# A change to a kernel

A Trainium2 kernel in Tile for eight cores. Each change is traced through the code before it is run; then its result is given, and at the end why.

## The inputs

From the reference program:

~~~python
kernel_name = 'mk_adj_resnorm_d1_adj_r2_dffa20'
_drawn_inputs = setup_float32
def setup_float32(seed: int=0):
    np.random.seed(seed)
    _w = jnp.asarray
    def _rec_inputs():
        import jax
        import jax.numpy as jnp
        _gk = jax.random.key(0)
        x = -0.0002928 + 1 * jax.random.normal(jax.random.fold_in(_gk, 1), (8192, 128), jnp.float32)
        _w = (1.0 + jnp.arange(8192, dtype=jnp.float32)) ** (-0.5)
        _w = _w / _w.mean()
        _pij = jnp.clip(0.000976562 * _w[:, None] * _w[None, :], 0.0, 1.0)
        _a = jax.random.uniform(jax.random.fold_in(_gk, 2), (8192, 8192)) < _pij
        _a = jnp.logical_or(_a, jnp.eye(8192, dtype=bool))
        _af = _a.astype(jnp.float32)
        _af = _af * jax.random.uniform(jax.random.fold_in(_gk, 3), (8192, 8192), jnp.float32, 0.05, 6.10351e-05)
        adj = _af
        return (x, adj)
    x, adj = _rec_inputs()
    def _L0_gnn_setup():
        import jax, jax.numpy as jnp
        import numpy as np
        N_NODES = 8192
        D_FEAT = 128
        key = jax.random.key(0)
        k1, k2, k3, k4 = jax.random.split(key, 4)
        X = jax.random.normal(k1, (N_NODES, D_FEAT), dtype=jnp.float32)
        A_hat = jax.random.uniform(k2, (N_NODES, N_NODES), dtype=jnp.float32) / N_NODES
        w = jax.random.uniform(k3, (N_NODES,), dtype=jnp.float32)
        W_agg = jax.random.normal(k4, (D_FEAT, D_FEAT), dtype=jnp.float32) / np.sqrt(D_FEAT)
        return {'X': X, 'A_hat': A_hat, 'w': w, 'W_agg': W_agg}
    _L0_gnn_all = _L0_gnn_setup()
    _L0_gnn_in = {k: v for k, v in _L0_gnn_all.items() if k in ('w', 'W_agg')}
    del _L0_gnn_all
    return {'x': x, 'adj': adj, 'L0_gnn_w': _L0_gnn_in['w'], 'L0_gnn_W_agg': _L0_gnn_in['W_agg']}
def setup_float32(seed=0):
    import zlib
    import numpy as np
    out = dict(_drawn_inputs(seed))
    spreads = {}
    factors = {}
    for name, (base, spread) in spreads.items():
        noise = np.random.default_rng([zlib.crc32(name.encode()), seed]).standard_normal(out[name].shape)
        drawn = base * np.exp(spread * noise) if base else spread * noise
        out[name] = jnp.asarray(drawn.astype(out[name].dtype))
    for name, factor in factors.items():
        out[name] = (out[name] * factor).astype(out[name].dtype)
    return out
def setup_inputs():
    return {k: jnp.asarray(v).astype(jnp.bfloat16) for k, v in setup_float32(0).items()}
~~~

## The kernel

This version passes the check below.

~~~python
import concourse.bass as bass
import concourse.tile as tile
from concourse import mybir
from concourse.libnrt import (
    PhysicalAddress,
    get_dma_mask_from_physical,
    logical_to_physical_core_id,
)
FP32 = mybir.dt.float32
BF16 = mybir.dt.bfloat16
ALU = mybir.AluOpType
ACTF = mybir.ActivationFunctionType
N_CORES = 8
N = 8192
D = 128
ROWS = N // N_CORES
CHUNKS = (256, 256, 256, 128, 64, 64)
EPS = 1e-5
def input_shard_spec():
    return {
        "adj": (("core_a", "core_b", "hbm"), None),
        "L0_gnn_w": (("core_a", "core_b", "hbm"),),
    }
def rank0_route(arm):
    lead = arm.logical - arm.logical % N_CORES
    target = logical_to_physical_core_id(lead, arm.node_id_4, trn_type="TRN2")
    mask = get_dma_mask_from_physical(arm.pa.phys, target)
    return PhysicalAddress.from_phys(target), mask
def kernel(tc: tile.TileContext, ins: dict, outs: list) -> None:
    nc = tc.nc
    x, adj, w, wagg = ins["x"], ins["adj"], ins["L0_gnn_w"], ins["L0_gnn_W_agg"]
    out = outs[0]
    pid = nc.partition_id()
    is0 = pid == 0
    with (
        tc.sbuf_pool(name="const", bufs=1) as cpool,
        tc.sbuf_pool(name="araw", bufs=10) as apool,
        tc.sbuf_pool(name="work", bufs=2) as work,
        tc.sbuf_pool(name="tp", bufs=2) as tpool,
        tc.psum_pool(name="pagg", bufs=2) as pagg,
        tc.psum_pool(name="pout", bufs=2) as pout,
    ):
        x_sb = cpool.tile([128, 64, D], BF16, name="x_sb")
        nc.sync.dma_start(x_sb[:], x[:, :].rearrange("(p t) f -> p t f", p=128))
        w_sb = cpool.tile([D, D], BF16, name="w_sb")
        nc.scalar.dma_start(w_sb[:], wagg[:, :])
        s_bc = cpool.tile([128, ROWS], BF16, name="s_bc")
        nc.scalar.dma_start(s_bc[:], w[:].unsqueeze(0).to_broadcast([128, ROWS]))
        s_f = cpool.tile([128, ROWS], FP32, name="s_f")
        nc.scalar.activation(s_f[:], s_bc[:], ACTF.Sigmoid)
        eps_sb = cpool.tile([128, 1], FP32, name="eps_sb")
        nc.gpsimd.memset(eps_sb[:], EPS)
        x2s = []
        off = 0
        for c, n in enumerate(CHUNKS):
            p = min(n, 128)
            k = n // p
            xo = cpool.tile([p, k, D], BF16, name=f"xo{c}")
            nc.scalar.dma_start(
                xo[:], x[bass.ds(pid * ROWS + off, n), :].rearrange("(p k) f -> p k f", p=p)
            )
            wo = cpool.tile([p, k], BF16, name=f"wo{c}")
            nc.scalar.dma_start(wo[:], w[off : off + n].rearrange("(p k) -> p k", p=p))
            so = cpool.tile([p, k], FP32, name=f"so{c}")
            nc.scalar.activation(so[:], wo[:], ACTF.Sigmoid)
            nc.gpsimd.tensor_scalar(so[:], so[:], -1.0, 2.0, ALU.mult, ALU.add)
            x2 = cpool.tile([p, k, D], FP32, name=f"x2{c}")
            for j in range(k):
                nc.gpsimd.tensor_scalar(x2[:, j], xo[:, j], so[:, j : j + 1], None, ALU.mult)
            x2s.append(x2)
            off += n
        ys = []
        off = 0
        for c, n in enumerate(CHUNKS):
            g = n // 32
            t_sb = tpool.tile([128, g, 32, 32, 2], BF16, name="t_sb", tag=f"t{n}")
            for i in range(g):
                a_sb = apool.tile([128, 2048], BF16, name="a_sb")
                r0 = off + 32 * i
                nc.sync.dma_start(
                    a_sb[:],
                    adj[r0 : r0 + 32, :].rearrange("c (q m) -> q c m", q=4),
                )
                src = a_sb[:].bitcast(FP32).rearrange("p (r b) -> p b r", r=32)
                dst = t_sb[:, i].rearrange("p b c e -> p (b c e)").bitcast(FP32)
                nc.vector.transpose(dst.rearrange("p (b c) -> p b c", b=32), src)
            ps = pagg.tile([128, n], FP32, name="ps")
            for t in range(64):
                b, e = t // 2, t % 2
                nc.tensor.matmul(
                    ps[:],
                    lhsT=x_sb[:, t],
                    rhs=t_sb[:, :, b, :, e],
                    start=(t == 0),
                    stop=(t == 63),
                )
            p = min(n, 128)
            k = n // p
            ag = work.tile([128, n], BF16, name="ag")
            nc.vector.tensor_tensor(ag[:], ps[:], s_f[:, off : off + n], ALU.mult)
            po = pout.tile([p, k, D], FP32, name="po")
            agv = ag[:].rearrange("f (p k) -> f k p", k=k)
            for j in range(k):
                nc.tensor.matmul(po[:, j], lhsT=agv[:, j], rhs=w_sb[:], start=True, stop=True)
            y = work.tile([p, k, D], FP32, name="y")
            nc.vector.scalar_tensor_tensor(y[:], po[:], 0.0, x2s[c][:], ALU.max, ALU.add)
            st = work.tile([p, k, 6], FP32, name="st")
            mv = work.tile([p, k, 2], FP32, name="mv")
            for j in range(k):
                nc.vector.bn_stats(st[:, j], y[:, j])
                nc.vector.bn_aggr(mv[:, j], st[:, j])
            rs = work.tile([p, k], FP32, name="rs")
            nc.scalar.activation(rs[:], mv[:, :, 1], ACTF.Sqrt, bias=eps_sb[:p])
            nc.vector.reciprocal(rs[:], rs[:])
            yo = cpool.tile([p, k, D], BF16, name=f"yo{c}")
            for j in range(k):
                nc.vector.tensor_scalar(
                    yo[:, j], y[:, j], mv[:, j, 0:1], rs[:, j : j + 1], ALU.subtract, ALU.mult
                )
            ys.append(yo)
            off += n
        recvs = []
        for c, n in enumerate(CHUNKS):
            p = min(n, 128)
            k = n // p
            recvs.append(cpool.tile([p, N_CORES, k, D], BF16, name=f"recv{c}"))
        with tc.collective(
            replica_groups=[list(range(N_CORES))],
            shared_outs=[r[:] for r in recvs],
            sems=len(CHUNKS),
        ) as cc:
            off = 0
            for c, n in enumerate(CHUNKS):
                p = min(n, 128)
                for arm in tc.SwitchCoreId([mybir.EngineType.Pool], n=512):
                    rank = arm.logical % N_CORES
                    pa, mask = rank0_route(arm)
                    cc.remote_dma(
                        recvs[c][:, rank],
                        ys[c][:],
                        remote_sem=cc.sems[c],
                        pid=pa.pnc,
                        routing_id=pa.rid,
                        dma_engine_mask=mask,
                    )
                    if rank == 0:
                        total = 0
                        lead = arm.logical
                        for r in range(N_CORES):
                            src = logical_to_physical_core_id(lead + r, arm.node_id_4, trn_type="TRN2")
                            total += get_dma_mask_from_physical(src, arm.pa.phys).bit_count()
                        cc.wait_inc(cc.sems[c], total, acquire=[recvs[c][:]])
                dst = out[:, :].rearrange("(r i) f -> r i f", r=N_CORES)[:, off : off + n]
                nc.sync.dma_start(
                    dst.rearrange("r (p k) f -> p r k f", p=p), recvs[c][:], cond=is0
                )
                off += n
~~~

## The check

Each version is built for the chip and then run in the instruction-level simulator with its race detector on. The run must end, and the outputs must be finite and agree with the reference within bounds. A version can fail by a data race, a semaphore race, a deadlock, NaN or inf, wrong values, a read of memory that it has not written, or a refusal by the build. The simulator fills memory that was never written with NaN and refuses most reads of bytes that still belong to an earlier tile. Tile gives a tile its slot at its first write; tiles of one tag take their slots in the order in which the code first writes them, while other ready work may be reordered; a deadlock over slots is found when the kernel is built. The race detector takes semaphore waits and drains, with what follows from them, as order. Queue order serves between TensorE's matmuls and transposes, except in the row-tile case below; on another engine it does not order a compute instruction's write after an earlier compute instruction's read, whatever the distance. It also counts as data races, when nothing orders them, two engines on one PSUM bank and 32-partition quadrant, reads included; two matmuls from different row tiles of one tiling mode into one bank and quadrant; and two Pool instructions in which different Q7 cores both read or both write the same 16 partitions, the cores being counted from each operand's start partition. A wait on an engine's compute instruction covers its earlier compute instructions. Most reads of SBUF or PSUM bytes last written under another tensor's name are refused, padding included.

## Change 1, to the kernel above

~~~diff
--- before.py
+++ after.py
@@ -10,148 +10,370 @@
 BF16 = mybir.dt.bfloat16
 ALU = mybir.AluOpType
 ACTF = mybir.ActivationFunctionType
+ENG = mybir.EngineType
 N_CORES = 8
 N = 8192
 D = 128
-ROWS = N // N_CORES
-CHUNKS = (256, 256, 256, 128, 64, 64)
+HALF = N // 2
+PAIR_ROWS = 2048
 EPS = 1e-5
+class Chunk:
+    def __init__(self, name, off, n):
+        self.name, self.off, self.n = name, off, n
+        self.own, self.p = n // 2, n // 4
+class Direct:
+    def __init__(self, name, off, n):
+        self.name, self.off, self.n, self.k = name, off, n, n // 32
+SHARED = [Chunk("a0", 0, 512), Chunk("a1", 512, 512), Chunk("a2", 1024, 512), Chunk("b", 1536, 384)]
+DIRECT = [Direct("d0", 1920, 96), Direct("d1", 2016, 32)]
+D_OFF = DIRECT[0].off
+D_ROWS = PAIR_ROWS - D_OFF
 def input_shard_spec():
-    return {
-        "adj": (("core_a", "core_b", "hbm"), None),
-        "L0_gnn_w": (("core_a", "core_b", "hbm"),),
-    }
-def rank0_route(arm):
+    return {"adj": (("core_a", "core_b"), "hbm")}
+def route(arm, rank):
     lead = arm.logical - arm.logical % N_CORES
-    target = logical_to_physical_core_id(lead, arm.node_id_4, trn_type="TRN2")
+    target = logical_to_physical_core_id(lead + rank, arm.node_id_4, trn_type="TRN2")
     mask = get_dma_mask_from_physical(arm.pa.phys, target)
     return PhysicalAddress.from_phys(target), mask
+def arrivals(arm, ranks):
+    lead = arm.logical - arm.logical % N_CORES
+    total = 0
+    for r in ranks:
+        src = logical_to_physical_core_id(lead + r, arm.node_id_4, trn_type="TRN2")
+        total += get_dma_mask_from_physical(src, arm.pa.phys).bit_count()
+    return total
 def kernel(tc: tile.TileContext, ins: dict, outs: list) -> None:
     nc = tc.nc
-    x, adj, w, wagg = ins["x"], ins["adj"], ins["L0_gnn_w"], ins["L0_gnn_W_agg"]
-    out = outs[0]
-    pid = nc.partition_id()
-    is0 = pid == 0
     with (
         tc.sbuf_pool(name="const", bufs=1) as cpool,
-        tc.sbuf_pool(name="araw", bufs=10) as apool,
-        tc.sbuf_pool(name="work", bufs=2) as work,
-        tc.sbuf_pool(name="tp", bufs=2) as tpool,
-        tc.psum_pool(name="pagg", bufs=2) as pagg,
+        tc.sbuf_pool(name="araw", bufs=20) as apool,
+        tc.sbuf_pool(name="work", bufs=3) as work,
+        tc.sbuf_pool(name="tp", bufs=3) as tpool,
+        tc.psum_pool(name="pagg", bufs=3) as pagg,
         tc.psum_pool(name="pout", bufs=2) as pout,
+        tc.psum_pool(name="psig", bufs=1) as psig,
     ):
-        x_sb = cpool.tile([128, 64, D], BF16, name="x_sb")
-        nc.sync.dma_start(x_sb[:], x[:, :].rearrange("(p t) f -> p t f", p=128))
-        w_sb = cpool.tile([D, D], BF16, name="w_sb")
-        nc.scalar.dma_start(w_sb[:], wagg[:, :])
-        s_bc = cpool.tile([128, ROWS], BF16, name="s_bc")
-        nc.scalar.dma_start(s_bc[:], w[:].unsqueeze(0).to_broadcast([128, ROWS]))
-        s_f = cpool.tile([128, ROWS], FP32, name="s_f")
-        nc.scalar.activation(s_f[:], s_bc[:], ACTF.Sigmoid)
-        eps_sb = cpool.tile([128, 1], FP32, name="eps_sb")
+        part = {
+            c.name: cpool.tile([128, c.own], BF16, name=f"part_{c.name}") for c in SHARED
+        }
+        recv = {
+            c.name: cpool.tile([c.p, N_CORES, 2, D], BF16, name=f"recv_{c.name}") for c in SHARED
+        }
+        for d in DIRECT:
+            recv[d.name] = cpool.tile([128, N_CORES, d.n], BF16, name=f"recv_{d.name}")
+            nc.vector.memset(recv[d.name][:], 0.0)
+        shared = [t[:] for t in part.values()] + [t[:] for t in recv.values()]
+        with (
+            tc.collective(
+                replica_groups=[list(range(N_CORES))],
+                shared_outs=shared,
+                sems=2 * len(SHARED) + len(DIRECT),
+            ) as cc,
+            tc.manual_schedule(
+                engines={ENG.DVE, ENG.PE, ENG.Activation, ENG.SP, ENG.Pool}
+            ),
+        ):
+            Body(tc, cc, ins, outs[0], part, recv, cpool, apool, work, tpool, pagg, pout, psig).run()
+class Body:
+    def __init__(self, tc, cc, ins, out, part, recv, cpool, apool, work, tpool, pagg, pout, psig):
+        self.tc, self.nc, self.cc = tc, tc.nc, cc
+        self.ins, self.out, self.part, self.recv = ins, out, part, recv
+        self.cpool, self.apool, self.work, self.tpool = cpool, apool, work, tpool
+        self.pagg, self.pout, self.psig = pagg, pout, psig
+        names = [c.name for c in SHARED]
+        self.xsem = {n: cc.sems[i] for i, n in enumerate(names)}
+        gathered = names + [d.name for d in DIRECT]
+        self.gsem = {n: cc.sems[len(names) + i] for i, n in enumerate(gathered)}
+        self.hooks = []
+        self.y, self.mv, self.rs = {}, {}, {}
+    def setup(self):
+        nc, cpool = self.nc, self.cpool
+        x, w, wagg = self.ins["x"], self.ins["L0_gnn_w"], self.ins["L0_gnn_W_agg"]
+        pid = nc.partition_id()
+        h = pid & 1
+        pair = nc.s_assert_within(pid >> 1, 0, 3)
+        self.h, self.is0 = h, pid == 0
+        self.x_sb = [cpool.tile([128, 16, D], BF16, name=f"x_sb{m}") for m in range(2)]
+        x_half = x[bass.ds(h * HALF, HALF), :].rearrange("(q m r u) f -> m q r (u f)", q=4, m=2, r=32)
+        for m in range(2):
+            nc.scalar.dma_start(self.x_sb[m][:], x_half[m])
+        x2row = x[:, :].rearrange("(q k) f -> q (k f)", k=2)
+        w2row = w[:].rearrange("(q k) -> q k", k=2)
+        base = pair * (PAIR_ROWS // 2) + h
+        na = SHARED[0].p * 3
+        w_row = cpool.tile([1, D_ROWS], BF16, name="w_row")
+        nc.gpsimd.dma_start(
+            w_row[:], w[bass.ds(pair * PAIR_ROWS + D_OFF, D_ROWS)].unsqueeze(0)
+        )
+        b = SHARED[3]
+        wo_a = cpool.tile([128, 3, 2], BF16, name="wo_a")
+        wo_b = cpool.tile([b.p, 1, 2], BF16, name="wo_b")
+        wo_d = {d.name: cpool.tile([128, d.k], BF16, name=f"wo_{d.name}") for d in DIRECT}
+        xo_a = cpool.tile([128, 3, 2 * D], BF16, name="xo_a")
+        xo_b = cpool.tile([b.p, 1, 2 * D], BF16, name="xo_b")
+        xo_d = {d.name: cpool.tile([128, d.k, D], BF16, name=f"xo_{d.name}") for d in DIRECT}
+        w_sb = self.w_sb = cpool.tile([D, D], BF16, name="w_sb")
+        with nc.allow_non_contiguous_dma(reason="per-row scalars"):
+            nc.gpsimd.dma_start(
+                wo_a[:], w2row[bass.ds(base, na, step=2)].rearrange("(s p) k -> p s k", s=3)
+            )
+            nc.gpsimd.dma_start(wo_b[:, 0], w2row[bass.ds(base + b.off // 2, b.p, step=2)])
+            for d in DIRECT:
+                nc.gpsimd.dma_start(
+                    wo_d[d.name][:],
+                    bass.AP(tensor=w, offset=d.off, ap=[[PAIR_ROWS, 4], [d.k, 32], [1, d.k]]),
+                )
+        nc.gpsimd.dma_start(w_sb[:], wagg[:, :])
+        nc.gpsimd.dma_start(
+            xo_a[:], x2row[bass.ds(base, na, step=2)].rearrange("(s p) c -> p s c", s=3)
+        )
+        nc.gpsimd.dma_start(xo_b[:, 0], x2row[bass.ds(base + b.off // 2, b.p, step=2)])
+        for d in DIRECT:
+            nc.gpsimd.dma_start(
+                xo_d[d.name][:],
+                bass.AP(
+                    tensor=x, offset=d.off * D, ap=[[PAIR_ROWS * D, 4], [d.k * D, 32], [1, d.k * D]]
+                ),
+            )
+        eps_sb = self.eps_sb = cpool.tile([128, 1], FP32, name="eps_sb")
         nc.gpsimd.memset(eps_sb[:], EPS)
-        x2s = []
-        off = 0
-        for c, n in enumerate(CHUNKS):
-            p = min(n, 128)
-            k = n // p
-            xo = cpool.tile([p, k, D], BF16, name=f"xo{c}")
-            nc.scalar.dma_start(
-                xo[:], x[bass.ds(pid * ROWS + off, n), :].rearrange("(p k) f -> p k f", p=p)
-            )
-            wo = cpool.tile([p, k], BF16, name=f"wo{c}")
-            nc.scalar.dma_start(wo[:], w[off : off + n].rearrange("(p k) -> p k", p=p))
-            so = cpool.tile([p, k], FP32, name=f"so{c}")
-            nc.scalar.activation(so[:], wo[:], ACTF.Sigmoid)
-            nc.gpsimd.tensor_scalar(so[:], so[:], -1.0, 2.0, ALU.mult, ALU.add)
-            x2 = cpool.tile([p, k, D], FP32, name=f"x2{c}")
-            for j in range(k):
-                nc.gpsimd.tensor_scalar(x2[:, j], xo[:, j], so[:, j : j + 1], None, ALU.mult)
-            x2s.append(x2)
-            off += n
-        ys = []
-        off = 0
-        for c, n in enumerate(CHUNKS):
-            g = n // 32
-            t_sb = tpool.tile([128, g, 32, 32, 2], BF16, name="t_sb", tag=f"t{n}")
+        ones = cpool.tile([1, 128], BF16, name="ones")
+        nc.gpsimd.memset(ones[:], 1.0)
+        sg_a = cpool.tile([128, 3, 2], FP32, name="sg_a")
+        sg_b = cpool.tile([b.p, 1, 2], FP32, name="sg_b")
+        nc.scalar.activation(sg_a[:], wo_a[:], ACTF.Sigmoid)
+        nc.scalar.activation(sg_b[:], wo_b[:], ACTF.Sigmoid)
+        sn_a = cpool.tile([128, 3, 2], FP32, name="sn_a")
+        sn_b = cpool.tile([b.p, 1, 2], FP32, name="sn_b")
+        nc.scalar.activation(sn_a[:], wo_a[:], ACTF.Sigmoid, scale=-1.0)
+        nc.scalar.activation(sn_b[:], wo_b[:], ACTF.Sigmoid, scale=-1.0)
+        sn_d = {d.name: cpool.tile([128, d.k], FP32, name=f"sn_{d.name}") for d in DIRECT}
+        for d in DIRECT:
+            nc.scalar.activation(sn_d[d.name][:], wo_d[d.name][:], ACTF.Sigmoid, scale=-1.0)
+        pw = self.psig.tile([128, D_ROWS], FP32, name="pw")
+        nc.tensor.matmul(pw[:], lhsT=ones[:], rhs=w_row[:], start=True, stop=True)
+        self.s_bc = cpool.tile([128, D_ROWS], FP32, name="s_bc")
+        nc.scalar.activation(self.s_bc[:], pw[:], ACTF.Sigmoid)
+        warm = cpool.tile([128, 1], FP32, name="warm")
+        nc.scalar.activation(warm[:], eps_sb[:], ACTF.Sqrt)
+        self.sg, self.x2 = {}, {}
+        for i, c in enumerate(SHARED):
+            if c is b:
+                xo, sn, self.sg[c.name] = xo_b[:, 0], sn_b[:, 0], sg_b[:, 0]
+            else:
+                xo, sn, self.sg[c.name] = xo_a[:, i], sn_a[:, i], sg_a[:, i]
+            self.keep(c.name, c.p, 2, xo.rearrange("p (k f) -> p k f", k=2), sn)
+        for d in DIRECT:
+            self.keep(d.name, 128, d.k, xo_d[d.name][:], sn_d[d.name][:])
+        self.yo = {c.name: self.cpool.tile([c.p, 2, D], BF16, name=f"yo_{c.name}") for c in SHARED}
+        for d in DIRECT:
+            self.yo[d.name] = self.cpool.tile([128, d.k, D], BF16, name=f"yo_{d.name}")
+    def keep(self, name, p, k, xo, sn):
+        nc = self.nc
+        nc.gpsimd.tensor_scalar(sn, sn, 1.0, None, ALU.add)
+        x2 = self.cpool.tile([p, k, D], FP32, name=f"x2_{name}")
+        for j in range(k):
+            nc.gpsimd.tensor_scalar(x2[:, j], xo[:, j], sn[:, j : j + 1], None, ALU.mult)
+        self.x2[name] = x2
+    def swap(self, c, agp):
+        for arm in self.tc.SwitchCoreId([ENG.Pool], n=512):
+            rank = arm.logical % N_CORES
+            pa, mask = route(arm, rank ^ 1)
+            self.cc.remote_dma(
+                self.part[c.name][:], agp[:, 1 - rank % 2],
+                remote_sem=self.xsem[c.name],
+                pid=pa.pnc, routing_id=pa.rid, dma_engine_mask=mask,
+            )
+            self.cc.wait_inc(
+                self.xsem[c.name], arrivals(arm, [rank ^ 1]), acquire=[self.part[c.name][:]]
+            )
+    def gather(self, name, src):
+        dst = self.recv[name]
+        for arm in self.tc.SwitchCoreId([ENG.Pool], n=512):
+            rank = arm.logical % N_CORES
+            pa, mask = route(arm, 0)
+            self.cc.remote_dma(
+                dst[:, rank], src,
+                remote_sem=self.gsem[name],
+                pid=pa.pnc, routing_id=pa.rid, dma_engine_mask=mask,
+            )
+            if rank == 0:
+                self.cc.wait_inc(
+                    self.gsem[name], arrivals(arm, range(N_CORES)), acquire=[dst[:]]
+                )
+    def load(self, src, cols):
+        raw = self.apool.tile([128, cols], BF16, name="raw", tag=f"raw{cols}",
+                              bufs=20 if cols == 1024 else 2)
+        self.nc.sync.dma_start(raw[:], src)
+        return raw
+    def transpose(self, dst, raw, ms):
+        pairs = raw[:].bitcast(FP32).rearrange("p (m r b) -> p m b r", m=ms, r=32)
+        flat = dst.rearrange("p t c e -> p (t c e)").bitcast(FP32)
+        self.nc.vector.transpose(flat.rearrange("p (m b c) -> p m b c", m=ms, b=8), pairs)
+    def unit(self, off, n, pieces=1):
+        nc, g = self.nc, n // 32
+        adj = self.ins["adj"]
+        nt, cols = 32 // pieces, 1024 // pieces
+        ps = self.pagg.tile([128, 128], FP32, name="ps")
+        for m in range(pieces):
+            t_sb = self.tpool.tile([128, g, nt // 2, 32, 2], BF16, name="t_sb",
+                                   tag=f"t{g}_{pieces}", bufs=3 if g == 4 else pieces)
             for i in range(g):
-                a_sb = apool.tile([128, 2048], BF16, name="a_sb")
-                r0 = off + 32 * i
-                nc.sync.dma_start(
-                    a_sb[:],
-                    adj[r0 : r0 + 32, :].rearrange("c (q m) -> q c m", q=4),
+                src = adj[off + 32 * i : off + 32 * i + 32, :].rearrange("c (q m) -> q c m", q=4)
+                raw = self.load(src[:, :, m * cols : (m + 1) * cols], cols)
+                self.transpose(t_sb[:, i], raw, 2 // pieces)
+                self.groups += 1.0 / pieces
+                self.run_hooks()
+            for tt in range(nt):
+                t = m * nt + tt
+                nc.tensor.matmul(
+                    ps[:, :n], lhsT=self.x_sb[t // 16][:, t % 16],
+                    rhs=t_sb[:, :, tt // 2, :, tt % 2],
+                    start=(t == 0), stop=(t == 31),
                 )
-                src = a_sb[:].bitcast(FP32).rearrange("p (r b) -> p b r", r=32)
-                dst = t_sb[:, i].rearrange("p b c e -> p (b c e)").bitcast(FP32)
-                nc.vector.transpose(dst.rearrange("p (b c) -> p b c", b=32), src)
-            ps = pagg.tile([128, n], FP32, name="ps")
-            for t in range(64):
-                b, e = t // 2, t % 2
+        return ps
+    def run_hooks(self):
+        while self.hooks and self.hooks[0][0] <= self.groups:
+            self.hooks.pop(0)[1]()
+    def at(self, lag, fn):
+        self.hooks.append((self.groups + lag, fn))
+        self.hooks.sort(key=lambda e: e[0])
+    def project(self, c, agp):
+        nc, p = self.nc, c.p
+        po = self.pout.tile([128, 2, D], FP32, name="po")
+        for k in range(2):
+            mine = agp[:, bass.ds(self.h, 1), :].rearrange("f o (p k) -> f (o k) p", k=2)[:, k]
+            nc.tensor.matmul(po[:p, k], lhsT=mine, rhs=self.w_sb[:], start=True, stop=False)
+            other = self.part[c.name][:].rearrange("f (p k) -> f k p", k=2)[:, k]
+            nc.tensor.matmul(po[:p, k], lhsT=other, rhs=self.w_sb[:], start=False, stop=True)
+        z = self.work.tile([128, 2, D], FP32, name="z")
+        for k in range(2):
+            nc.scalar.activation(
+                z[:p, k], po[:p, k], ACTF.Relu, scale=self.sg[c.name][:, k : k + 1]
+            )
+        self.y[c.name] = z
+    def stats(self, name, p, k):
+        nc = self.nc
+        y = self.y[name]
+        st = self.work.tile([128, 3, 6], FP32, name="st")
+        mv = self.work.tile([128, 3, 2], FP32, name="mv")
+        rs = self.work.tile([128, 3], FP32, name="rs")
+        for j in range(k):
+            nc.vector.bn_stats(st[:p, j], y[:p, j])
+        for j in range(k):
+            nc.vector.bn_aggr(mv[:p, j], st[:p, j])
+        nc.scalar.activation(rs[:p, :k], mv[:p, :k, 1], ACTF.Sqrt, bias=self.eps_sb[:p])
+        self.mv[name], self.rs[name] = mv, rs
+    def shared_stats(self, c):
+        z = self.y[c.name]
+        self.nc.vector.tensor_tensor(z[: c.p], z[: c.p], self.x2[c.name][:], ALU.add)
+        self.stats(c.name, c.p, 2)
+    def normalise(self, name, p, k):
+        nc = self.nc
+        mv, rs, y = self.mv[name], self.rs[name], self.y[name]
+        nb = self.work.tile([128, 3], FP32, name="nb")
+        nc.vector.reciprocal(rs[:p, :k], rs[:p, :k])
+        nc.vector.scalar_tensor_tensor(
+            nb[:p, :k], mv[:p, :k, 0], -1.0, rs[:p, :k], ALU.mult, ALU.mult
+        )
+        for j in range(k):
+            nc.scalar.activation(
+                self.yo[name][:, j], y[:p, j], ACTF.Identity,
+                bias=nb[:p, j : j + 1], scale=rs[:p, j : j + 1],
+            )
+    def shared_finish(self, c):
+        self.normalise(c.name, c.p, 2)
+        self.gather(c.name, self.yo[c.name][:])
+    def shared_chunk(self, c, lags):
+        agp = self.work.tile([128, 2, c.own], BF16, name="agp", tag=f"agp{c.n}", bufs=2)
+        for s in range(c.n // 128):
+            ps = self.unit(c.off + 128 * s, 128)
+            self.nc.scalar.copy(
+                agp[:, :, 64 * s : 64 * s + 64].rearrange("f h (p k) -> f p h k", k=2),
+                ps[:].rearrange("f (p h k) -> f p h k", h=2, k=2),
+            )
+        self.swap(c, agp)
+        self.last_agp = agp
+        for lag, fn in zip(
+            lags,
+            (lambda: self.project(c, agp), lambda: self.shared_stats(c), lambda: self.shared_finish(c)),
+        ):
+            self.at(lag, fn)
+    def direct_evac(self, d, ps):
+        ag = self.work.tile([128, d.n], BF16, name=f"ag_{d.name}", bufs=1)
+        o = d.off - D_OFF
+        self.nc.vector.tensor_tensor(
+            ag[:], ps[:, : d.n], self.s_bc[:, o : o + d.n], ALU.mult
+        )
+        self.gather(d.name, ag[:])
+    def direct_project(self, d):
+        nc = self.nc
+        po = self.pout.tile([128, d.k, D], FP32, name=f"po_{d.name}", bufs=1)
+        for b in range(d.k):
+            for hh in range(2):
+                lhsT = self.recv[d.name][:].rearrange("f (q h) (i k) -> f h k q i", h=2, k=d.k)
                 nc.tensor.matmul(
-                    ps[:],
-                    lhsT=x_sb[:, t],
-                    rhs=t_sb[:, :, b, :, e],
-                    start=(t == 0),
-                    stop=(t == 63),
+                    po[:, b], lhsT=lhsT[:, hh, b], rhs=self.w_sb[:],
+                    start=(hh == 0), stop=(hh == 1),
                 )
-            p = min(n, 128)
-            k = n // p
-            ag = work.tile([128, n], BF16, name="ag")
-            nc.vector.tensor_tensor(ag[:], ps[:], s_f[:, off : off + n], ALU.mult)
-            po = pout.tile([p, k, D], FP32, name="po")
-            agv = ag[:].rearrange("f (p k) -> f k p", k=k)
-            for j in range(k):
-                nc.tensor.matmul(po[:, j], lhsT=agv[:, j], rhs=w_sb[:], start=True, stop=True)
-            y = work.tile([p, k, D], FP32, name="y")
-            nc.vector.scalar_tensor_tensor(y[:], po[:], 0.0, x2s[c][:], ALU.max, ALU.add)
-            st = work.tile([p, k, 6], FP32, name="st")
-            mv = work.tile([p, k, 2], FP32, name="mv")
-            for j in range(k):
-                nc.vector.bn_stats(st[:, j], y[:, j])
-                nc.vector.bn_aggr(mv[:, j], st[:, j])
-            rs = work.tile([p, k], FP32, name="rs")
-            nc.scalar.activation(rs[:], mv[:, :, 1], ACTF.Sqrt, bias=eps_sb[:p])
-            nc.vector.reciprocal(rs[:], rs[:])
-            yo = cpool.tile([p, k, D], BF16, name=f"yo{c}")
-            for j in range(k):
-                nc.vector.tensor_scalar(
-                    yo[:, j], y[:, j], mv[:, j, 0:1], rs[:, j : j + 1], ALU.subtract, ALU.mult
-                )
-            ys.append(yo)
-            off += n
-        recvs = []
-        for c, n in enumerate(CHUNKS):
-            p = min(n, 128)
-            k = n // p
-            recvs.append(cpool.tile([p, N_CORES, k, D], BF16, name=f"recv{c}"))
-        with tc.collective(
-            replica_groups=[list(range(N_CORES))],
-            shared_outs=[r[:] for r in recvs],
-            sems=len(CHUNKS),
-        ) as cc:
-            off = 0
-            for c, n in enumerate(CHUNKS):
-                p = min(n, 128)
-                for arm in tc.SwitchCoreId([mybir.EngineType.Pool], n=512):
-                    rank = arm.logical % N_CORES
-                    pa, mask = rank0_route(arm)
-                    cc.remote_dma(
-                        recvs[c][:, rank],
-                        ys[c][:],
-                        remote_sem=cc.sems[c],
-                        pid=pa.pnc,
-                        routing_id=pa.rid,
-                        dma_engine_mask=mask,
-                    )
-                    if rank == 0:
-                        total = 0
-                        lead = arm.logical
-                        for r in range(N_CORES):
-                            src = logical_to_physical_core_id(lead + r, arm.node_id_4, trn_type="TRN2")
-                            total += get_dma_mask_from_physical(src, arm.pa.phys).bit_count()
-                        cc.wait_inc(cc.sems[c], total, acquire=[recvs[c][:]])
-                dst = out[:, :].rearrange("(r i) f -> r i f", r=N_CORES)[:, off : off + n]
-                nc.sync.dma_start(
-                    dst.rearrange("r (p k) f -> p r k f", p=p), recvs[c][:], cond=is0
-                )
-                off += n
+        self.po_d = getattr(self, "po_d", {})
+        self.po_d[d.name] = po
+    def direct_stats(self, d):
+        y = self.work.tile([128, d.k, D], FP32, name=f"y_{d.name}", bufs=1)
+        self.nc.vector.scalar_tensor_tensor(
+            y[:], self.po_d[d.name][:], 0.0, self.x2[d.name][:], ALU.max, ALU.add
+        )
+        self.y[d.name] = y
+        self.stats(d.name, 128, d.k)
+    def direct_last(self, d):
+        nc = self.nc
+        mv, rs, y = self.mv[d.name], self.rs[d.name], self.y[d.name]
+        nc.vector.reciprocal(rs[:, : d.k], rs[:, : d.k])
+        for j in range(d.k):
+            nc.vector.tensor_scalar(
+                self.yo[d.name][:, j], y[:, j], mv[:, j, 0:1], rs[:, j : j + 1],
+                ALU.subtract, ALU.mult,
+            )
+    def store_shared(self, c):
+        dst = bass.AP(
+            tensor=self.out, offset=c.off * D,
+            ap=[[4 * D, c.p], [PAIR_ROWS * D, 4], [1, 4 * D]],
+        )
+        src = self.recv[c.name][:].rearrange("p (q h) k f -> p q (h k f)", h=2)
+        self.nc.sync.dma_start(dst, src, cond=self.is0)
+    def store_direct(self, d):
+        dst = bass.AP(
+            tensor=self.out, offset=d.off * D,
+            ap=[[PAIR_ROWS * D, 4], [d.k * D, 32], [1, d.k * D]],
+        )
+        self.nc.sync.dma_start(
+            dst, self.yo[d.name][:].rearrange("p k f -> p (k f)"), cond=self.is0
+        )
+    def run(self):
+        self.groups = 0.0
+        self.setup()
+        a0, a1, a2, b = SHARED
+        d0, d1 = DIRECT
+        for c in (a0, a1):
+            self.shared_chunk(c, (8, 10, 11))
+        self.shared_chunk(a2, (8, 10, 11))
+        self.shared_chunk(b, (99, 99, 99))
+        self.hooks = []
+        agp_b = self.last_agp
+        ps0 = self.unit(d0.off, d0.n)
+        ps1 = self.unit(d1.off, d1.n, 2)
+        self.direct_evac(d0, ps0)
+        self.direct_evac(d1, ps1)
+        self.project(b, agp_b)
+        self.shared_stats(b)
+        self.direct_project(d0)
+        self.direct_project(d1)
+        self.shared_finish(b)
+        self.direct_stats(d0)
+        self.normalise(d0.name, 128, d0.k)
+        self.direct_stats(d1)
+        self.direct_last(d1)
+        for c in SHARED:
+            self.store_shared(c)
+        self.store_direct(d0)
+        self.store_direct(d1)
~~~

### Trace

1. Hunks in order.
 - Constants and classes: four SHARED chunks (512, 512, 512, 384 rows) and two DIRECT ones (offset 1920 with 96 rows, offset 2016 with 32).
 - `input_shard_spec`: adj becomes [2048, 4096] per core; `L0_gnn_w` is whole.
 - `route`, `arrivals`: any target rank, any list of sources.
 - `kernel`: new pools, `part`/`recv` tiles, a memset of the direct `recv`, 10 semaphores, all work inside the collective under `manual_schedule`.
 - `setup`, `keep`: strided loads of x and w, the sigmoids, `pw`, `x2`.
 - `swap`, `gather`: pair exchange, then sending to rank 0.
 - `load`, `transpose`, `unit`, hooks: aggregation over half the columns.
 - `project` through `direct_last`, the stores and `run`: new epilogue order.

2. Do the adj columns meet the right x rows? `x_half` uses `(q m r u)` with q=4, m=2, r=32, so u=16: partition 32q+r of `x_sb[m]` at u holds row 1024q+512m+16r+u. `raw` has partition 32q+c; its fp32 index is 256m+8r+b, which is bf16 column 512m+16r+2b+e. After the 32x32 transposes, partition 32q+r, block 8m+b, column c. Matmul t reads block t//2 and half t%2, with `x_sb[t // 16][:, t % 16]`. For t=0: m=0, u=0. For t=17: block 8, e=1, so m=1, b=0, u=1. For t=31: block 15, e=1, u=15. All agree. With pieces=2, columns 512m onward give nt=16 and t=16m+tt, which agrees too.

3. Does the pair split put the right rows on each core? The old code's `pid * ROWS` with ("core_a","core_b","hbm") makes hbm the lowest bit, so pair = pid>>1 and h = pid&1. The copy `f (p h k)` sends column 4P+2h+k to `agp[:, h, 2P+k]`, with s contributing 64 per unit, i.e. P=32s+p. x and w are read at row pair 1024·pair+h+2P, which is row 2048·pair+4P+2h+k; chunk s adds 256 row pairs, equal to 2·128 in the `(s p)` split. Chunk b starts at 768 = 1536/2. `swap` sends `agp[:, 1 - rank % 2]` to rank^1, so `part` holds the partner's partial sum for this core's half. The store writes `(h k f)` runs of 512 elements at 4P. Every index matches.

4. Is the arithmetic the same? Relu(sg·po) equals relu of the scaled row. sigmoid(-w)+1 equals 2 - sigmoid(w). The direct chunks scale each partial sum by `s_bc`, made by a K=1 product of ones and `w_row`, which broadcasts exactly. `direct_project` adds hh=0 and 1; lhsT `(i k)` gives partition 32q+i, block b, i.e. row 2048q+off+ik+b, as in `xo_d` and `store_direct`. The values stand.

5. PSUM banks: `ps` 3, `po` 2, `po_d0` 1 (1536 B), `po_d1` 1, `pw` 1: 8 of 8. Do groups clear each other's bits? The Trainium skill's PSUM page says `first_mm` clears the whole bank on the written quadrants. In `project`, k=0 finishes both matmuls before k=1 starts; `direct_project` finishes each b before the next; `ps` groups have a bank each, and hooks run before the unit's matmuls. A completed block keeps its data, since only bits are cleared.

6. SBUF: the largest parts are raw 40 KiB + 2 KiB, t tiles 24 + 6 + 2 KiB, recv about 18 KiB, x_sb 8 KiB. The rest is small, far below 208 KiB.

7. Can fixed program order deadlock over slots? Hooks for a0 are due at groups 24, 26, 27, for a1 at 40, 42, 43, for a2 at 56, 58, 59; b ends at 60, so all of a2's run. b's hooks at lag 99 are dropped and `run` calls those functions itself. `agp512` has 2 slots: a2's first write comes at group 36, after a0's project at 24. `z`, `mv`, `rs` have 3 slots and the fourth use (b) follows a0's normalise. `ps0` and `ps1` are both live with 3 slots. `t1_2` has two slots for two pieces. No first write needs a release that stands later.

8. Can the cores wait on each other for ever? Pool order is identical everywhere: swap a0, gather a0 (27), swap a1 (32), gather a1, and so on. Each swap sends before it waits. Rank 0 stops in gather a0 until all send; the others need only rank 0's swap a0, already sent. The same holds for each later pair. The cycle does not exist.

9. Semaphores: xsem takes increments from one partner, and `arrivals(arm, [rank ^ 1])` counts the same mask that sender uses. gsem takes eight senders with one wait. There are ten separate semaphores, one wait each on a core.

10. Who writes what is read? `part` is read after `wait_inc` with acquire on every rank. Direct `recv` is read on every rank, but filled remotely only on rank 0; the `memset(recv[d.name][:], 0.0)` before the collective fills it elsewhere, so those ranks compute finite throwaway values. Could a remote write meet the memset on rank 0? It stands before the collective whose `shared_outs` lists the tile, so the collective's readiness signal covers it. Shared `recv` is read only under `cond=self.is0`, after acquire. b's 96 partitions are matched by `[:p]` everywhere.

11. Is `agp` reuse at a2 safe against a0's outgoing remote DMA? The copy into the slot is a tracked write after the tracked read of `agp[:, 1 - rank % 2]`; the local project and swap both precede it. The printed lines show no untracked access, though how remote sends report their local end is not shown.

12. Operand legality: the 4-D transpose has three free dims of fp32, in SBUF both sides. `mine` slices with register `h` and merges `(o k)` with o of size 1, which needs no real merge; whether the builder accepts it is not visible. Pool touches no PSUM: `keep` reads only SBUF, all from partition 0. ACT reads `po`, `pw` and `ps`; bias and scale are fp32 [p, 1].

13. Weighing: no certain fault was found. The riskiest new access is the direct `recv` read on every rank, closed by the memset and the acquire on rank 0; next come the register-sliced `mine` and the reuse of `agp`. The forecast is a pass, with leftover risk in a build refusal or an ordering refusal around remote sends.

Verdict before the run: it passes the check (chance of passing: 73 in 100).

### Result

The version was refused by the build.

~~~text
AssertionError: matmul: the stationary operand (lhsT) lowers to [[768, 128], [192, 4], [3, 32]], which must be a [K, M] pattern with exactly one free dimension (got 3 dims including the partition dim); slice or rearrange lhsT so its free dims merge (the compiler back end: "RHS AP can only have one free dimension")
~~~

## Trying a fix

The message prints the stationary operand as `[[768, 128], [192, 4], [3, 32]]`. These are the numbers of `direct_project(d0)`: `recv` has 8 slots of 96 columns, so its row is 768. The view `f (q h) (i k) -> f h k q i` walks q over every second slot, a step of 2·96 = 192, and i by k = 3. The 32 values of i cover only 96 elements, so q and i cannot merge, while a `lhsT` may have one free dimension. `d1` has the same slip with steps 64 and 1. The line `lhsT = self.recv[d.name]...` sets it off. A repair can put the four ranks of one half side by side. Choosing the receiving slot in `gather` does so without a copy. The shared chunks keep rank order for their store; the two operands in `project` already have one free dimension.

~~~diff
--- before.py
+++ after.py
@@ -188,11 +188,12 @@
                 self.xsem[c.name], arrivals(arm, [rank ^ 1]), acquire=[self.part[c.name][:]]
             )
-    def gather(self, name, src):
+    def gather(self, name, src, by_half=False):
         dst = self.recv[name]
         for arm in self.tc.SwitchCoreId([ENG.Pool], n=512):
             rank = arm.logical % N_CORES
             pa, mask = route(arm, 0)
+            slot = (rank % 2) * (N_CORES // 2) + rank // 2 if by_half else rank
             self.cc.remote_dma(
-                dst[:, rank], src,
+                dst[:, slot], src,
                 remote_sem=self.gsem[name],
                 pid=pa.pnc, routing_id=pa.rid, dma_engine_mask=mask,
@@ -306,5 +307,5 @@
             ag[:], ps[:, : d.n], self.s_bc[:, o : o + d.n], ALU.mult
         )
-        self.gather(d.name, ag[:])
+        self.gather(d.name, ag[:], by_half=True)
     def direct_project(self, d):
         nc = self.nc
@@ -312,5 +313,6 @@
         for b in range(d.k):
             for hh in range(2):
-                lhsT = self.recv[d.name][:].rearrange("f (q h) (i k) -> f h k q i", h=2, k=d.k)
+                flat = self.recv[d.name][:].rearrange("f s n -> f (s n)")
+                lhsT = flat.rearrange("f (h i k) -> f h k i", h=2, k=d.k)
                 nc.tensor.matmul(
                     po[:, b], lhsT=lhsT[:, hh, b], rhs=self.w_sb[:],
~~~

Each half now holds four adjacent slots, so i runs over 128 values with step 3 for `d0` and step 1 for `d1`: one free dimension. Output partition 32q+i still meets the row that `xo_d` and `store_direct` use. The eight slots stay distinct, and sizes and semaphore counts are unchanged. The remaining risk lies in code after this point that the refusal hid: the direct epilogue, the hand-built store patterns, slot order and the ordering of remote sends. Chance of passing: 66 in 100.

The patched version passed the check.

The run confirms that the new slot order lets both direct chunks through the build and gives correct values in the simulator; the patched version was not run on a chip. The patch cures the fault: the same partial sums meet the same rows. It adds no wait or copy and gives up no part of the change. `direct_project` builds this operand for `d0` and `d1` alike, and both gathers pass `by_half=True`, so the slot choice and the new view together mend both.

## Why change 1 failed

The rule that decides the case is stated by the message: after lowering, the stationary operand is a [K, M] pattern with exactly one free dimension. Two free dimensions made by splitting, slicing or reordering a buffer merge where the outer step equals the inner step times the inner count.

Before the change each `lhsT` came from one core's own tile. `x_sb[:, t]` is one run, and `agv[:, j]` walks a single `ag` tile with one step, so nothing from another core's slot could lie between its columns.

On a chip. The build refuses this version, so no program exists and nothing reaches a chip.

The trace in hindsight. Step 12, the operand check, went wrong by omission. It examined the transpose, `mine` and the engines' memories, but not `lhsT=lhsT[:, hh, b]`. Step 4 had looked at that very operand and asked only which rows it named: "lhsT `(i k)` gives partition 32q+i, block b". A pattern that names the right elements is not always one that a matmul can take. The printed shape `[128, N_CORES, d.n]`, with `(q h)` split and h fixed, shows the gap.

The `other` and `mine` operands in `project` each leave one free dimension longer than 1, which is the contrast to notice. The doubt about `mine` is settled by the patched version, which keeps that line and passes.

Step 8 says "Rank 0 stops in gather a0" and that each swap "sends before it waits". Neither is a stop of the Pool engine: `wait_inc` by default holds no engine, and later accesses of the acquired buffers wait. The conclusion that no cycle exists still holds.

To carry over. When a change builds a matmul's lhsT by splitting, slicing or reordering a buffer, write its steps and counts down, leave out free dimensions of count 1, and test that each outer step equals the next inner step times its count, so that one free dimension remains.
